# A change to a kernel

A Trainium2 kernel in raw Bass. Each change is traced through the code before it is run; then its result is given, and at the end why.

## The inputs

From the reference program:

~~~python
kernel_name = 'mk_cond_seq_d2_seqx_r4_9a159a'
~~~

The reference program's inputs, by name, type and shape:

~~~text
x: float32 [64, 64, 256]
cond_1024: float32 [64, 256]
mask_BxS_bf0: bool [64, 64]
L0_cond_Wqkv: float32 [256, 768]
L0_cond_Wproj: float32 [256, 256]
L0_cond_bproj: float32 [256]
L0_cond_W1: float32 [256, 1024]
L0_cond_b1: float32 [1024]
L0_cond_W2: float32 [1024, 256]
L0_cond_b2: float32 [256]
L0_cond_g1: float32 [256]
L0_cond_be1: float32 [256]
L0_cond_g2: float32 [256]
L0_cond_be2: float32 [256]
L0_cond_Wada: float32 [256, 1536]
L0_cond_bada: float32 [1536]
L1_cond_w_adaln1: float32 [512, 256]
L1_cond_b_adaln1: float32 [512]
L1_cond_w_adaln2: float32 [512, 256]
L1_cond_b_adaln2: float32 [512]
L1_cond_wq: float32 [256, 256]
L1_cond_bq: float32 [256]
L1_cond_wk: float32 [256, 256]
L1_cond_bk: float32 [256]
L1_cond_wv: float32 [256, 256]
L1_cond_bv: float32 [256]
L1_cond_wo: float32 [256, 256]
L1_cond_bo: float32 [256]
L1_cond_w1: float32 [1024, 256]
L1_cond_b1: float32 [1024]
L1_cond_w2: float32 [256, 1024]
L1_cond_b2: float32 [256]
~~~

## The kernel

This version passes the check below. Parts that the changes do not touch are left out, as marked.

~~~python
from contextlib import ExitStack
import numpy as np
import concourse.bass as bass
from concourse import mybir
F32 = mybir.dt.float32
F32R = mybir.dt.float32r
BF16 = mybir.dt.bfloat16
U8 = mybir.dt.uint8
ALU = mybir.AluOpType
ACT = mybir.ActivationFunctionType
AX = mybir.AxisListType
P = 128
NSEQ, S, D = 64, 64, 256
H, HD = 16, 16
MLP = 1024
BS = 8
NB = NSEQ // BS
BT = BS * S
NT = BT // P
KT = D // P
# ... lines 21 to 27 stand in the diff
MASKED = -1e30
SCALE = HD ** -0.5
COLS = {}
# ... lines 31 to 37 stand in the diff
class Step:
    def __init__(self, attn, mlp, nxt, before_attn=None, before_mlp=None, late=False):
        self.attn, self.mlp, self.nxt = attn, mlp, nxt
        self.before_attn, self.before_mlp, self.late = before_attn, before_mlp, late
def even_step(i):
    return Step((2 * i - 1, 0, i), (2 * i - 2, 1, i - 2), (2 * i, 1, i - 1), (1, i - 2), (0, i - 1))
# ... lines 44 to 54 stand in the diff
    step(odd_step(NB - 1, last=True))
    step(Step((2 * NB - 1, 1, NB - 1), (2 * NB - 2, 1, NB - 2), None, (1, NB - 2), (0, NB - 1)))
    step(Step(None, (2 * NB - 1, 1, NB - 1), None, (1, NB - 1), (1, NB - 2)))
def wait(eng, sem, value):
    if isinstance(value, int) and value <= 0:
        return
    eng.wait_ge(sem, value)
def build(nc, a, out):
    with ExitStack() as ctx:
        def sb(name, shape, dt=F32):
            return ctx.enter_context(nc.sbuf_tensor(name, shape, dt))
        def sem(name):
            return ctx.enter_context(nc.semaphore(name))
# ... lines 68 to 73 stand in the diff
        wqkv = [[sb(f"wqkv{l}_{part}", [P, KT, 3 * D], F32R) for part in ("hi", "lo")] for l in range(2)]
        wproj = [[sb(f"wproj{l}_{part}", [P, KT, D], F32R) for part in ("hi", "lo")] for l in range(2)]
        w1 = [[sb(f"w1_{l}_{part}", [P, KT, MLP], F32R) for part in ("hi", "lo")] for l in range(2)]
        w2 = [sb(f"w2_{l}", [P, MC, D]) for l in range(2)]
        mod_mul = sb("mod_mul", [P, 2, 2, KT, NSEQ])
        mod_add = sb("mod_add", [P, 2, 2, KT, NSEQ])
# ... lines 80 to 89 stand in the diff
        xn = sb("xn", [P, NT, D])
        xm = [sb(f"xm_{part}", [P, KT, BT], F32R) for part in ("hi", "lo")]
        gate_bias = sb("gate_bias", [P, 2, D])
        gate_a = sb("gate_a", [P, NT, D])
        stats_a_buf = sb("stats_a", [P, NT, 6])
# ... lines 95 to 103 stand in the diff
        recip = sb("recip", [P, 2, PP, 2])
        attn_n = sb("attn_n", [P, 2, PP, 2, HD])
        attnT = [sb(f"attnT_{part}", [P, KT, BT], F32R) for part in ("hi", "lo")]
# ... lines 107 to 112 stand in the diff
        ve_m = sb("ve_m", [P, NT])
        rstd_m = sb("rstd_m", [P, NT])
        hid = sb("hid", [P, MC, BT])
        gated_m = sb("gated_m", [P, 2, D])
        tmp_mod = sb("tmp_mod", [P, 2, BT])
        wada = hid[:, 0:6, :].rearrange("p a b -> p (a b)").rearrange("p (k n) -> p k n", k=KT)
        wad1 = probsT[:, :, :].rearrange("p k n -> p (k n)").rearrange("p (k n) -> p k n", k=KT)
# ... lines 120 to 133 left out
        bank_s = [ctx.enter_context(nc.psum_tensor(f"bank_s{i}", [P, 512], F32)) for i in range(2)]
        bank_t = [ctx.enter_context(nc.psum_tensor(f"bank_t{i}", [P, 512], F32)) for i in range(2)]
        bank_o = [ctx.enter_context(nc.psum_tensor(f"bank_o{i}", [P, 512], F32)) for i in range(2)]
        bank_l = [ctx.enter_context(nc.psum_tensor(f"bank_l{i}", [P, 512], F32)) for i in range(2)]
        q_bank, k_bank = (bank_t[0], bank_s[0]), (bank_t[1], bank_s[1])
        v_at = (bank_o[1][:, 0:D], bank_o[1][:, D:2 * D], bank_t[0][:, 0:D], bank_t[1][:, 0:D])
        gate_dram = nc.dram_tensor("gate_table", [2, NSEQ, D], F32, kind="Internal").ap()
        ident_loaded, const_loaded, cond_loaded, cols_loaded = sem("ident_loaded"), sem("const_loaded"), sem("cond_loaded"), sem("cols_loaded")
        bada_loaded = sem("bada_loaded")
        rows_loaded, wada_a_loaded, wada_loaded, wad1_loaded = sem("rows_loaded"), sem("wada_a_loaded"), sem("wada_loaded"), sem("wad1_loaded")
        wqkv_loaded, wproj_loaded, w1_loaded, w2_loaded = sems("wqkv_loaded"), sems("wproj_loaded"), sems("w1_loaded"), sems("w2_loaded")
        zeroed, setup_dve, setup_exp = sem("zeroed"), sem("setup_dve"), sem("setup_exp")
        bk_ready, pool_const = sem("bk_ready"), sem("pool_const")
        silu_ready, mods_done, gates_done, fold_done = sem("silu_ready"), sem("mods_done"), sem("gates_done"), sem("fold_done")
        tables_ready, gates_ready = sem("tables_ready"), sem("gates_ready")
        x_loaded, gate_a_loaded, gate_m_loaded = sem("x_loaded"), sem("gate_a_loaded"), sem("gate_m_loaded")
        pad_loaded, pad_ready = sem("pad_loaded"), sem("pad_ready")
        stored = sem("stored")
        stats_done_a, var_done_a, rstd_done_a, xn_done_a = sem("stats_done_a"), sem("var_done_a"), sem("rstd_done_a"), sem("xn_done_a")
        aggr_done_a = sem("aggr_done_a")
        xnT_done_a, mod_mul_a, mod_add_a = sem("xnT_done_a"), sem("mod_mul_a"), sem("mod_add_a")
        hi_done_a, lo_done_a, hi_done_m, lo_done_m = sem("hi_done_a"), sem("lo_done_a"), sem("hi_done_m"), sem("lo_done_m")
        wproj_hi, wproj_lo = sems("wproj_hi"), sems("wproj_lo")
        wqkv_hi, wqkv_lo, w1_hi, w1_lo = sems("wqkv_hi"), sems("wqkv_lo"), sems("w1_hi"), sems("w1_lo")
# ... lines 158 to 164 stand in the diff
        proj_done = sem("proj_done")
        res_a_ready, attn_out = sems("res_a_ready"), sems("attn_out")
        block1_ready = sem("block1_ready")
        proj_gated = sem("proj_gated")
        proj_read = [proj_gated, attn_out[1]]
        bias_a, bias_m = sem("gated_bias_a"), sem("gated_bias_m")
        stats_done_m, aggr_done_m, var_done_m, rstd_done_m, xn_done_m = sem("stats_done_m"), sem("aggr_done_m"), sem("var_done_m"), sem("rstd_done_m"), sem("xn_done_m")
        xnT_done_m, mod_mul_m, mod_add_m = sem("xnT_done_m"), sem("mod_mul_m"), sem("mod_add_m")
        up_done, gelu_done, down_done = sem("up_done"), sem("gelu_done"), sem("down_done")
        res_m_ready, mlp_out = sems("res_m_ready"), sems("mlp_out")
        down_gated = sem("down_gated")
# ... lines 176 to 179 left out
        def col(name, k=0):
            at = COLS[name][0] + k
            return cols[:, at:at + 1]
# ... lines 183 to 186 left out
        def _(sp):
            def load_x(b):
                sp.dma_start(attn_in(0, b)[:, :, :], x_v[b]).then_inc(x_loaded, 16)
            def load_gate(which, dst, b, loaded):
                for s in range(2):
                    src = gate_v[which, b, s]
                    sp.dma_start(dst[s * S:(s + 1) * S, :, :], src.unsqueeze(0).to_broadcast([S, NT, D])).then_inc(loaded, 8 * 2)
            def load_pad(at):
                sp.dma_start(pad_u8[:, :], a["pad"][bass.ds(at, BT)].unsqueeze(0).to_broadcast([P, BT])).then_inc(pad_loaded, 16)
            def load_stage(stages, name, loaded):
                for k in range(KT):
                    sp.dma_start(stages[k], a[name][k * P:(k + 1) * P, :]).then_inc(loaded, 16)
            wada_v = a["wada"].rearrange("(k p) n -> p k n", p=P)
            sp.dma_start(condT[:, :, :], a["condT"].rearrange("(k p) n -> p k n", p=P)).then_inc(cond_loaded, 16)
            load_x(0)
            sp.dma_start(wada[:, :, 0:2 * D], wada_v[:, :, 0:2 * D]).then_inc(wada_a_loaded, 16)
            sp.dma_start(cols[:, :], a["cols"]).then_inc(cols_loaded, 16)
            sp.dma_start(ident[:, :], a["ident"]).then_inc(ident_loaded, 16)
# ... lines 205 to 210 stand in the diff
            sp.dma_start(wad2, a["wad2"].rearrange("(k p) n -> p k n", p=P)).then_inc(wad1_loaded, 16)
            for l in range(2):
                load_stage(stage_wproj[l], f"wproj{l}", wproj_loaded[l])
                sp.dma_start(w2[l][:, :, :], a[f"w2_{l}"].rearrange("(k p) n -> p k n", p=P)).then_inc(w2_loaded[l], 16)
            sp.wait_ge(mods_done, 2)
            sp.wait_ge(gates_done, 1)
            load_stage(stage_w1[0], "w1_0", w1_loaded[0])
            load_stage(stage_wqkv[1], "wqkv1", wqkv_loaded[1])
            sp.wait_ge(gates_ready, 2)
            sp.dma_start(gate_dram.rearrange("g s d -> s g d"), gates[:, :, :]).then_inc(stored, 16)
            sp.wait_ge(stored, 16)
            load_gate(0, gate_a, 0, gate_a_loaded)
            load_gate(1, gate_m, 0, gate_m_loaded)
            sp.wait_ge(wqkv_lo[0], KT)
            sp.wait_ge(wproj_lo[1], KT)
# ... lines 226 to 229 left out
            def step(st):
# ... lines 231 to 233 left out
                if st.mlp:
                    _, lm, bm = st.mlp
# ... lines 236 to 260 left out
        def _(pe):
            seen = set()
            def first_use(sem_, value=16):
                if sem_.name not in seen:
                    seen.add(sem_.name)
                    pe.wait_ge(sem_, value)
            def norm_transposes(n, xn_done, done, banks, free):
                for part, tiles in enumerate(PARTS):
                    wait(pe, xn_done, NT * n + tiles.stop)
                    for k in range(KT):
                        if part == 0:
                            free(k)
                        for t in tiles:
                            mm = pe.transpose(banks[k][:, t * P:(t + 1) * P], xn[:, t, k * P:(k + 1) * P], ident[:, :])
                        if part == 1:
                            mm.then_inc(done, 1)
            def split_products(out_, lhs, rhs, hi_ready=None, rest_ready=None):
                terms = ((0, 0), (1, 0), (0, 1))
                passes = [(k, w, x) for k in range(KT) for w, x in terms[:2]] + [(k, *terms[2]) for k in range(KT)]
                for i, (k, w, x) in enumerate(passes):
# ... lines 281 to 284 left out
                    mm = pe.matmul(out_, lhs(k, w, x), rhs(k, w, x), start=(i == 0), stop=(i == len(passes) - 1))
                return mm
# ... lines 287 to 293 stand in the diff
                    if m_before[0] is not None:
                        lp, bp = m_before[0]
# ... lines 296 to 298 left out
            def qkv(n, l, st_mlp):
                first_use(wqkv_hi[l], KT)
                first_use(wqkv_lo[l], KT)
                wait(pe, mod_mul_a, KT * (n + 1))
                for j in range(KT):
                    for c, bank in enumerate((q_bank[j], k_bank[j])):
                        at = c * D + j * P
                        split_products(bank[:, :], lambda k, w, x: wqkv[l][w][:, k, at:at + P], lambda k, w, x: xm[x][:, k, :],
                                       *(((hi_done_a, KT * n), (lo_done_a, KT * (n + 1))) if j == c == 0 else ())).then_inc(qk_done, 1)
                if st_mlp:
# ... lines 309 to 334 stand in the diff
                if x < 2:
                    wait(pe, v_act, 8 * n + 6 + 2 * x)
                    wait(pe, v_dve, 8 * n + 6 + 2 * x)
                else:
                    wait(pe, probsT_ready, BS * n + x - 1)
                for i in range(4):
                    mm = pe.transpose(bank_t[x % 2][:, i * P:(i + 1) * P], probs[:, x % 4, i * P:(i + 1) * P], ident[:, :])
                mm.then_inc(probsT_done, 1)
            def pv(n, l, s, before):
                if isinstance(n, int) and n == 0 and s == 0:
                    pe.wait_ge(gates_ready, 2)
                wait(pe, probsT_ready, BS * n + s // 2 * 2 + 2)
                wait(pe, attnT_rest, BS * n + s - 1)
                if s % 2 == 0:
                    if s >= 2:
                        wait(pe, proj_read[l], NT * before[2] + s // 2)
# ... lines 351 to 360 stand in the diff
                first_use(wproj_lo[l], KT)
                wait(pe, attnT_ready, BS * n + 2 * t + 2)
                wait(pe, attnT_rest, BS * n + 2 * t + 1)
                split_products(bank_o[0][:, 0:D], lambda k, w, x: attnT[x][:, k, t * P:(t + 1) * P], lambda k, w, x: wproj[l][w][:, k, :],
                               rest_ready=(attnT_rest, BS * n + 2 * t + 2)).then_inc(proj_done, 1)
            def up(m, l, c):
                first_use(w1_hi[l], KT)
                first_use(w1_lo[l], KT)
                if c == 0:
                    wait(pe, mod_mul_m, KT * (m + 1))
                if c >= 2:
                    wait(pe, gelu_done, MC * m + c - 1)
                split_products(bank_l[c % 2][:, :], lambda k, w, x: w1[l][w][:, k, c * P:(c + 1) * P], lambda k, w, x: xm[x][:, k, :],
                               *(((hi_done_m, KT * m), (lo_done_m, KT * (m + 1))) if c == 0 else ())).then_inc(up_done, 1)
            def down(m, l, b, t, first=0, end=MC, alone=False):
                first_use(w2_loaded[l])
                bank = bank_l[t % 2] if not alone else bank_s[t % 2]
# ... lines 378 to 381 left out
                for c in range(first, end):
                    if alone and t == 0:
                        wait(pe, gelu_done, MC * m + c + 1)
                    mm = pe.matmul(bank[:, 0:D], hid[:, c, t * P:(t + 1) * P], w2[l][:, c, :], start=(c == 0), stop=(c == MC - 1))
                if end == MC:
                    mm.then_inc(down_done, 1)
            def mods(bank, weights, vec):
                for i, w in enumerate(weights):
                    for j in range(KT):
                        for k in range(KT):
                            o0 = (i * KT + j) * NSEQ
                            mm = pe.matmul(bank[:, o0:o0 + NSEQ], w[:, k, j * P:(j + 1) * P], vec[:, k, :], start=(k == 0), stop=(k == KT - 1))
                mm.then_inc(mods_done, 1)
            def mods_m0_and_gates():
# ... lines 396 to 398 left out
                for g, at in enumerate((2, 5)):
                    for k in range(KT):
                        mm = pe.matmul(bank_o[0][0:NSEQ, g * D:(g + 1) * D], siluT[:, k, :], wada[:, k, at * D:(at + 1) * D], start=(k == 0), stop=(k == KT - 1))
                mm.then_inc(gates_done, 1)
            def mods_l1_and_fold():
# ... lines 404 to 408 left out
                for part in range(2):
                    for k in range(KT):
                        mm = pe.matmul(bank_l[0][:, 0:D], bv_wide[:, k, :], wproj[1][part][:, k, :].bitcast(F32), start=(part == k == 0), stop=(part == 1 and k == KT - 1))
                mm.then_inc(fold_done, 1)
# ... lines 413 to 417 left out
            def step(st):
# ... lines 419 to 421 left out
                if st.attn:
                    n, l, b = st.attn
                    before = (*(st.before_attn or (None, None)), b)
# ... lines 425 to 431 stand in the diff
                    transposes_m(m)
                    for c in range(MC):
                        up(m, lm, c)
# ... lines 435 to 441 stand in the diff
                    for c in range(MC // 2):
# ... lines 443 to 463 stand in the diff
                        down(m, lm, bm, 1, 0, 4)
                    elif st.mlp:
                        down(m, lm, bm, 2, 4, 6)
                    for s in (2 * g - 2, 2 * g - 1):
                        attn_transpose(n, s)
                    if st.mlp and g == 1:
                        up(m, lm, 7)
# ... lines 471 to 501 left out
        def _(dve):
# ... lines 503 to 519 left out
            def modulate(n, l, b, norm, banks, xnT_done, mul, add, last=None, soon=False):
                if last:
                    wait(dve, *last)
                def times(k):
                    wait(dve, xnT_done, KT * n + k + 1)
                    src = banks[k][:, :].rearrange("p (s q) -> p s q", q=S)
# ... lines 526 to 558 left out
            def modulate_a(n, l, b, m=None, soon=False):
                modulate(n, l, b, 0, bank_s, xnT_done_a, mod_mul_a, mod_add_a, None if m is None else (lo_done_m, KT * (m + 1)), soon)
# ... lines 561 to 563 left out
                variances(m, part, stats_m, mv_m, ve_m, stats_done_m, aggr_done_m, var_done_m, xn_done_m)
            def normalise_mlp(m, l, b, n):
# ... lines 566 to 581 stand in the diff
                for e, name in enumerate(("even", "odd")):
                    if l == 0:
                        i = dve.tensor_scalar(kpar[:, 1, e, :], k_bank[1][:, :], col(name), None, ALU.mult)
                    else:
                        i = dve.tensor_scalar(kpar[:, 1, e, :], k_bank[1][:, :], col("bk", 1), col(name), ALU.add, ALU.mult)
                    i.then_inc(k_dve, 1)
            def values(n, t):
                wait(dve, v_done, NT * n + max(t + 1, 2))
# ... lines 590 to 628 stand in the diff
                    wait(dve, proj_done, NT * n)
                at = attnT[0][:, :, s * S:(s + 1) * S]
                dve.tensor_tensor(attnT[1][:, :, s * S:(s + 1) * S], bank_o[s % 2][:, OT0:OT0 + P].rearrange("p (k q) -> p k q", k=KT), at.bitcast(F32), ALU.subtract).then_inc(attnT_rest, 1)
            def add_projection(n, l, b, t):
                wait(dve, proj_done, NT * n + t + 1)
                if l == 0:
                    wait(dve, gate_a_loaded, 32 * (b + 1))
                    dve.tensor_tensor(gated_a[:, t % 2, :], bank_o[0][:, 0:D], gate_a[:, t, :], ALU.mult).then_inc(proj_gated, 1)
                    wait(dve, proj_gated, NT * b + t + 1)
                    src = gated_a[:, t % 2, :]
                else:
                    src = bank_o[0][:, 0:D]
                wait(dve, res_a_ready[l], NT * b + t + 1)
                if isinstance(n, int) and n == 1:
                    dve.tensor_tensor(src, src, attn_in(l, b)[:, t, :], ALU.add).then_inc(block1_ready, 1)
# ... lines 644 to 655 left out
            def add_down(m, l, b, t, banks=bank_l):
                wait(dve, down_done, NT * m + t + 1)
                if l == 0:
# ... lines 659 to 661 left out
                    src = gated_m[:, t % 2, :]
# ... lines 663 to 666 left out
                else:
                    src = banks[t % 2][:, 0:D]
# ... lines 669 to 679 left out
            for i, name in enumerate(("bada_sc_a", "bada_sc_m", "sc1_1", "sc2_1")):
                at = COLS[name][0]
# ... lines 682 to 702 left out
            def tables_l1_and_fold():
                dve.wait_ge(mods_done, 3)
                for norm, sh in enumerate(("sh1_1", "sh2_1")):
                    for k in range(KT):
                        sc_ps = bank_l[1][:, (2 * norm * KT + k) * NSEQ:(2 * norm * KT + k + 1) * NSEQ]
                        sh_ps = bank_l[1][:, ((2 * norm + 1) * KT + k) * NSEQ:((2 * norm + 1) * KT + k + 1) * NSEQ]
                        dve.tensor_scalar(mod_mul[:, 1, norm, k, :], sc_ps, col1[:, 4 + 2 * norm + k:5 + 2 * norm + k], None, ALU.add)
                        i = dve.tensor_scalar(mod_add[:, 1, norm, k, :], sh_ps, col(sh, k), None, ALU.add)
# ... lines 711 to 713 left out
                dve.tensor_tensor(row("bproj_1"), bank_l[0][:, 0:D], row("bproj_1"), ALU.add).then_inc(tables_ready, 1)
            dve.wait_ge(setup_dve, 6)
            dve.wait_ge(mods_done, 1)
            table_l0(0, "g1", "be1", "bada_sh_a")
            dve.wait_ge(tables_ready, 1)
# ... lines 719 to 725 stand in the diff
                    m, lm, bm = st.mlp
                if not st.attn:
                    normalise_mlp(m, lm, bm, m)
                    modulate(m, lm, bm, 1, bank_l, xnT_done_m, mod_mul_m, mod_add_m, soon=True)
                    rest(m, hi_done_m, lo_done_m)
                    for t in range(NT):
# ... lines 732 to 741 stand in the diff
                if st.mlp:
                    modulate(m, lm, bm, 1, bank_l, xnT_done_m, mod_mul_m, mod_add_m, (lo_done_a, KT * (n + 1)))
                for t in range(NT):
                    if st.mlp and t == 1:
                        rest(m, hi_done_m, lo_done_m)
# ... lines 747 to 754 stand in the diff
                def finish_mlp_tile(t):
                    add_down(m, lm, bm, t)
# ... lines 757 to 763 left out
                def finish_tiles(t):
                    for s in (2 * t, 2 * t + 1):
                        rest_attnT(n, s)
                    if t == 2 and st.nxt and not st.late:
                        normalise_a(*st.nxt, m if st.mlp else -1, (1,))
                    if t == 2 and st.nxt and st.nxt[1] == 1:
                        pad_mask(st.nxt[0], st.nxt[2])
                    if t == 3 and st.nxt and not st.late:
                        rest(st.nxt[0], hi_done_a, lo_done_a, (1,))
                    if st.mlp and t == 1:
                        finish_mlp_tile(0)
                    if t == 3 and st.late:
                        variances_a(st.nxt[0], 0)
                    if t == 3:
                        variances_m(n, 0)
                    add_projection(n, l, b, t)
                    if not both_l0:
                        tile_stats_m(n, l, b, t)
                    if t == 3 and st.late:
                        normalise_a(*st.nxt, m, (0,))
                    elif t == 3:
                        variances_m(n, 1)
# ... lines 786 to 806 stand in the diff
                divide(n, 7)
                if st.nxt and not st.late:
                    rest(st.nxt[0], hi_done_a, lo_done_a, (0,))
                finish_tiles(3)
# ... lines 811 to 814 left out
                    rest(st.nxt[0], hi_done_a, lo_done_a)
# ... lines 816 to 828 stand in the diff
                    bias = 0.0 if l == 0 else bk_par[:, e:e + 1]
                    act.activation(kpar[:, 0, e, :], k_bank[0][:, :], ACT.Identity, bias=bias, scale=col(name)).then_inc(k_act, 1)
            def values(n, t):
                wait(act, v_done, NT * n + max(t + 1, 2))
# ... lines 833 to 840 stand in the diff
            def read_probsT(n, s):
                wait(act, probsT_done, BS * n + s + 1)
                wait(act, pv_done, BS * n + s // 2 * 2)
                act.activation(probsT[:, s % 2, :], bank_t[s % 2][:, :], ACT.Copy).then_inc(probsT_ready, 1)
            def read_attnT(n, s):
                wait(act, attn_nT_done, BS * n + s + 1)
                if s == 0:
                    wait(act, proj_done, NT * n)
                act.activation(attnT[0][:, :, s * S:(s + 1) * S], bank_o[s % 2][:, OT0:OT0 + P].rearrange("p (k q) -> p k q", k=KT), ACT.Copy).then_inc(attnT_ready, 1)
# ... lines 850 to 852 left out
            def gelu(m, l, c):
                wait(act, up_done, MC * m + c + 1)
                if c == 0 and isinstance(m, int) and m == 0:
                    act.wait_ge(w1_lo[0], KT)
                    act.wait_ge(wqkv_lo[1], KT)
                    act.wait_ge(w1_lo[1], KT)
                elif c == 0:
                    wait(act, down_done, NT * m)
                act.activation(hid[:, c, :], bank_l[c % 2][:, :], ACT.Gelu, bias=col(f"b1_{l}", c)).then_inc(gelu_done, 1)
            def modulated_hi(n, add, hi, read=None):
                if read:
                    wait(act, *read)
                for k in range(KT):
                    wait(act, add, KT * n + k + 1)
                    act.activation(xm[0][:, k, :], tmp_mod[:, k, :], ACT.Copy).then_inc(hi, 1)
            def weights_hi(stages, w, loaded, hi):
                act.wait_ge(loaded, 16 * KT)
                for k in range(KT):
                    act.activation(w[0][:, k, :], stages[k], ACT.Copy).then_inc(hi, 1)
            act.wait_ge(cond_loaded, 16)
            act.activation(siluT[:, :, :], condT[:, :, :], ACT.Exp, scale=-1.0).then_inc(setup_exp, 1)
# ... lines 874 to 883 stand in the diff
                if not st.attn:
                    load_gelu()
                    modulated_hi(m, mod_add_m, hi_done_m)
                    for c in range(MC):
# ... lines 888 to 896 stand in the diff
                    for i in (1, 0):
                        weights_hi(stage_wproj[i], wproj[i], wproj_loaded[i], wproj_hi[i])
                if st.mlp:
                    modulated_hi(m, mod_add_m, hi_done_m, (v_done, NT * (n + 1)))
                    load_gelu()
                    for c in range(MC // 2):
                        gelu(m, lm, c)
# ... lines 904 to 916 stand in the diff
                        gelu(m, lm, 7)
# ... lines 918 to 933 left out
        def _(pool):
            def rstd(n, part, ve, out_, var, xn_done, done):
                at = slice(PARTS[part].start, PARTS[part].stop)
# ... lines 937 to 943 left out
            def residual(l, b, kind, xn_done, count):
                x, gate, loaded, ready, gated, bias = ((attn_in(l, b), gate_a, gate_a_loaded, res_a_ready, bias_a, row(f"bproj_{l}")) if kind == "a" else
# ... lines 946 to 949 left out
                for t in range(NT):
                    if l == 0:
                        pool.tensor_tensor(gate_bias[:, t % 2, :], gate[:, t, :], bias, ALU.mult).then_inc(gated, 1)
                        wait(pool, gated, NT * b + t + 1)
                    pool.tensor_tensor(x[:, t, :], x[:, t, :], gate_bias[:, t % 2, :] if l == 0 else bias, ALU.add).then_inc(ready[l], 1)
            def weights_rest(stages, w, hi, lo):
                for k in range(KT):
# ... lines 957 to 972 stand in the diff
            def step(st):
                if st.mlp:
                    m, lm, bm = st.mlp
# ... lines 976 to 996 left out
def by_pair_parity(w):
    w = np.asarray(w)
    return w.reshape(PP, 2, 2 * HD, -1).transpose(1, 0, 2, 3).reshape(w.shape)
def kernel(**inputs):
    import concourse.bacc as bacc
    from concourse.bass_utils import run_bass_kernel_spmd
    v = {k: np.asarray(x) for k, x in inputs.items()}
    L0 = {k[8:]: x for k, x in v.items() if k.startswith("L0_cond_")}
# ... lines 1005 to 1010 stand in the diff
        "bada_sc_a": bada[1], "bada_sh_a": bada[0], "bada_sc_m": bada[4], "bada_sh_m": bada[3], "b1_0": L0["b1"],
# ... lines 1012 to 1017 stand in the diff
    arrays = {
        "x": v["x"].reshape(NSEQ * S, D),
        "pad": v["mask_BxS_bf0"].reshape(-1),
        "condT": v["cond_1024"].T,
# ... lines 1022 to 1028 stand in the diff
        "wqkv0": L0["Wqkv"], "wqkv1": np.concatenate([L1["wq"].T, L1["wk"].T, L1["wv"].T], axis=1),
        "wproj0": by_pair_parity(L0["Wproj"]), "wproj1": by_pair_parity(L1["wo"].T),
# ... lines 1031 to 1033 left out
    arrays = {k_: np.ascontiguousarray(x) for k_, x in arrays.items()}
# ... lines 1035 to 1040 left out
~~~

## The check

Each version is built for the chip and then run in the instruction-level simulator with its race detector on. The run must end, and the outputs must be finite and agree with the reference within bounds. A version can fail by a data race, a semaphore race, a deadlock, NaN or inf, wrong values, a read of memory that it has not written, or a refusal by the build. The simulator fills memory that was never written with NaN and refuses most reads of bytes that still belong to an earlier tile.

## Change 1, to the kernel above

~~~diff
--- before.py
+++ after.py
@@ -21,7 +21,7 @@
 MC = MLP // P
 PAIRS = P // (2 * HD)
 PP = H // 4
-VW = 4 * HD + 2
+VW = 2 * HD + 2
 OT0 = 384
 PARTS = (range(0, NT - 1), range(NT - 1, NT))
 EPS = 1e-5
@@ -31,7 +31,7 @@
 for _name, _n in (("g1", 2), ("be1", 2), ("g2", 2), ("be2", 2), ("bada_sc_a", 2), ("bada_sh_a", 2),
                   ("bada_sc_m", 2), ("bada_sh_m", 2), ("b1_0", 8), ("sc1_1", 2), ("sh1_1", 2),
                   ("sc2_1", 2), ("sh2_1", 2), ("bq", 2), ("bk", 2), ("bv", 2), ("b1_1", 8),
-                  ("even", 1), ("odd", 1)):
+                  ("even", 1), ("odd", 1), ("pair0", 1), ("pair1", 1)):
     COLS[_name] = (sum(n for _, n in COLS.values()), _n)
 NCOLS = sum(n for _, n in COLS.values())
 ROWS = ("bproj_0", "bproj_1", "b2_0", "b2_1")
@@ -44,11 +44,13 @@
 def odd_step(i, last=False):
     nxt = (2 * i + 1, 1, i) if last else (2 * i + 1, 0, i + 1)
     return Step((2 * i, 1, i - 1), (2 * i - 1, 0, i), nxt, (0, i), (1, i - 2), late=last)
+def n_pad(n):
+    return NB - 1 if n == 2 * NB - 1 else n // 2 - 1
 def schedule(eng, step):
     step(Step((0, 0, 0), None, (1, 0, 1)))
     step(Step((1, 0, 1), (0, 0, 0), (2, 1, 0), (0, 0), None, late=True))
     step(Step((2, 1, 0), (1, 0, 1), (3, 0, 2), (0, 1), (0, 0)))
-    with eng.Fori(2, NB - 1) as i:
+    for i in range(2, NB - 1):
         step(even_step(i))
         step(odd_step(i))
     step(even_step(NB - 1))
@@ -68,6 +70,7 @@
         def sems(name):
             return [sem(f"{name}_l0"), sem(f"{name}_l1")]
         ident = sb("ident", [P, P])
+        ident_bf = sb("ident_bf", [P, P], BF16)
         causal = sb("causal", [P, S], BF16)
         cols = sb("cols", [P, NCOLS])
         rows = sb("rows", [P, len(ROWS), D])
@@ -80,10 +83,10 @@
         carrier = sb("carrier", [P, 1])
         gelu_carrier = sb("gelu_carrier", [P, 1])
         bk_par = sb("bk_par", [P, 2])
+        bq_par = sb("bq_par", [P, 2])
         half_neg = sb("half_neg", [P, NT])
         condT = sb("condT", [P, KT, NSEQ])
         siluT = sb("siluT", [P, KT, NSEQ])
-        table_tmp = sb("table_tmp", [P, KT, NSEQ])
         col1 = sb("col1", [P, 8])
         x_in = [sb("x_in", [P, NT, D]), sb("x_mid", [P, NT, D])]
         x_attn = [sb(f"x_attn{l}", [P, NT, D]) for l in range(2)]
@@ -95,9 +98,9 @@
         mv_a = sb("mv_a", [P, NT, 2])
         ve_a = sb("ve_a", [P, NT])
         rstd_a = sb("rstd_a", [P, NT])
-        qexp = sb("qexp", [P, KT, BS, 2, S])
+        qsel = sb("qsel", [P, KT, 2, BT])
         kpar = sb("kpar", [P, KT, 2, BT])
-        vals = sb("vals", [P, BS, PP, VW])
+        vals = sb("vals", [P, BS, PP, 2, VW])
         probs = sb("probs", [P, 4, H // 2 * S])
         probsT = sb("probsT", [P, 2, H // 2 * S])
         row_max = sb("row_max", [P, 2, H // 2])
@@ -107,6 +110,7 @@
         gated_a = sb("gated_a", [P, 2, D])
         pad_u8 = sb("pad_u8", [P, BT], U8)
         pad_bf = sb("pad_bf", [P, BT], BF16)
+        table_tmp = pad_bf[:, 0:2 * KT * NSEQ].bitcast(F32).rearrange("p (k n) -> p k n", k=KT)
         gate_m = sb("gate_m", [P, NT, D])
         stats_m = sb("stats_m", [P, NT, 6])
         mv_m = sb("mv_m", [P, NT, 2])
@@ -158,7 +162,7 @@
         qk_done, v_done = sem("qk_done"), sem("v_done")
         q_act, q_dve, k_act, k_dve = sem("q_by_act"), sem("q_by_dve"), sem("k_by_act"), sem("k_by_dve")
         v_act, v_dve = sem("v_by_act"), sem("v_by_dve")
-        scores_done, masked, max_done, shifted, probs_ready = sem("scores_done"), sem("masked"), sem("max_done"), sem("shifted"), sem("probs_ready")
+        scores_done, max_done, shifted, probs_ready = sem("scores_done"), sem("max_done"), sem("shifted"), sem("probs_ready")
         probsT_done, probsT_ready, pv_done, recip_done = sem("probsT_done"), sem("probsT_ready"), sem("pv_done"), sem("recip_done")
         attn_n_ready, attn_nT_done, attnT_ready = sem("attn_n_ready"), sem("attn_nT_done"), sem("attnT_ready")
         attnT_rest = sem("attnT_rest")
@@ -205,6 +209,7 @@
             load_stage(stage_wqkv[0], "wqkv0", wqkv_loaded[0])
             sp.dma_start(wada[:, :, 2 * D:], wada_v[:, :, 2 * D:]).then_inc(wada_loaded, 16)
             sp.dma_start(causal[:, :], a["causal"]).then_inc(const_loaded, 16)
+            sp.dma_start(ident_bf[:, :], a["ident_bf"]).then_inc(const_loaded, 16)
             sp.dma_start(rows[:, :, :], a["rows"].unsqueeze(0).to_broadcast([P, len(ROWS), D])).then_inc(rows_loaded, 16)
             sp.dma_start(bada_gates, a["bada_gates"].unsqueeze(0).to_broadcast([NSEQ, 2, D])).then_inc(bada_loaded, 16)
             sp.dma_start(wad1, a["wad1"].rearrange("(k p) n -> p k n", p=P)).then_inc(wad1_loaded, 16)
@@ -287,7 +292,7 @@
             def transposes_a(n, after_step=None):
                 def free(k):
                     if after_step is not None:
-                        wait(pe, masked, BS * after_step + 7 + k)
+                        wait(pe, shifted, BS * after_step + 7 + k)
                 norm_transposes(n, xn_done_a, xnT_done_a, bank_s, free)
             def transposes_m(m):
                 def free(k):
@@ -309,26 +314,36 @@
                     transposes_m(st_mlp[0])
                 for t in range(NT):
                     if t == 2:
-                        wait(pe, q_act, 6 * n + 3)
-                        wait(pe, q_dve, 2 * n + 1)
+                        wait(pe, q_act, 2 * n + 2)
                     if t == 3:
                         wait(pe, k_act, 2 * n + 2)
                     split_products(v_at[t], lambda k, w, x: xm[x][:, k, t * P:(t + 1) * P], lambda k, w, x: wqkv[l][w][:, k, 2 * D:3 * D]).then_inc(v_done, 1)
-            def scores(n, g):
+            def scores(n, l, g):
                 if g == 0:
-                    wait(pe, q_act, 6 * n + 6)
+                    wait(pe, q_act, 2 * n + 2)
                     wait(pe, q_dve, 2 * n + 2)
                     wait(pe, k_act, 2 * n + 2)
                     wait(pe, k_dve, 2 * n + 2)
+                    if l == 1:
+                        wait(pe, pad_ready, n_pad(n) + 1)
+                    else:
+                        first_use(const_loaded, 32)
                 else:
-                    wait(pe, masked, BS * n + 2 * g)
+                    wait(pe, shifted, BS * n + 2 * g)
+                if l == 0:
+                    mask = causal[:, :].unsqueeze(1).to_broadcast([P, H // 2, S])
+                else:
+                    mask = pad_bf[:, g * P:(g + 1) * P].rearrange("p (s k) -> p s k", s=2).unsqueeze(2).to_broadcast([P, 2, H // 4, S])
+                for u in range(2):
+                    dst = bank_s[u][:, :].rearrange("p (x k) -> p x k", k=S) if l == 0 else bank_s[u][:, :].rearrange("p (s x k) -> p s x k", s=2, k=S)
+                    pe.matmul(dst, ident_bf[:, :], mask, start=True, stop=False)
                 for s in (2 * g, 2 * g + 1):
                     for j in range(KT):
                         for u in range(2):
-                            r, at = slice(u * S, (u + 1) * S), (s % 2 * KT + j) * P
-                            mm = pe.matmul(bank_s[u][:, at:at + P].rearrange("p (e k) -> p e k", e=2), qexp[r, j, s, :, :].rearrange("p a q -> p (a q)"),
-                                           kpar[r, j, :, s * S:(s + 1) * S], start=True, stop=True)
-                            if s % 2 and j == KT - 1:
+                            r, at, last = slice(u * S, (u + 1) * S), (s % 2 * KT + j) * P, s % 2 == 1 and j == KT - 1
+                            mm = pe.matmul(bank_s[u][:, at:at + P].rearrange("p (e k) -> p e k", e=2), qsel[r, j, :, s * S:(s + 1) * S],
+                                           kpar[r, j, :, s * S:(s + 1) * S], start=False, stop=last)
+                            if last:
                                 mm.then_inc(scores_done, 1)
             def probs_transposes(n, x):
                 wait(pe, probs_ready, BS * n + x + 1)
@@ -351,10 +366,11 @@
                     elif before[0] is not None:
                         wait(pe, proj_read[before[0]], NT * (before[1] + 1))
                 for pp in range(PP):
-                    mm = pe.matmul(bank_o[s % 2][:, pp * VW:(pp + 1) * VW], probsT[:, pp % 2, (s % 2 * KT + pp // 2) * P:(s % 2 * KT + pp // 2 + 1) * P], vals[:, s, pp, :], start=True, stop=True)
+                    for a in range(2):
+                        mm = pe.matmul(bank_o[s % 2][a * S:(a + 1) * S, pp * VW:(pp + 1) * VW], probsT[:, pp % 2, (s % 2 * KT + pp // 2) * P + a * S:(s % 2 * KT + pp // 2) * P + (a + 1) * S], vals[:, s, pp, a, :], start=True, stop=True)
                 mm.then_inc(pv_done, 1)
             def attn_transpose(n, s):
-                wait(pe, attn_n_ready, 16 * n + 2 * s + 2)
+                wait(pe, attn_n_ready, BS * n + s + 1)
                 pe.transpose(bank_o[s % 2][:, OT0:OT0 + P], attn_n[:, s % 2, :, :, :].rearrange("p a e d -> p (a e d)"), ident[:, :]).then_inc(attn_nT_done, 1)
             def project(n, l, t):
                 first_use(wproj_hi[l], KT)
@@ -425,7 +441,7 @@
                     qkv(n, l, st.mlp)
                     if isinstance(n, int) and n == 0:
                         mods_m0_and_gates()
-                        pe.wait_ge(zeroed, 4)
+                        pe.wait_ge(zeroed, 3)
                 if st.mlp:
                     m, lm, bm = st.mlp
                 if not st.attn:
@@ -435,7 +451,7 @@
                     for t in range(NT):
                         down(m, lm, bm, t, alone=True)
                     return
-                scores(n, 0)
+                scores(n, l, 0)
                 if isinstance(n, int) and n == 0:
                     mods_l1_and_fold()
                 if st.mlp:
@@ -443,21 +459,19 @@
                         up(m, lm, c)
                 for g in range(1, BS // 2):
                     if g == 1:
-                        scores(n, 1)
-                    if st.mlp and g == 1:
-                        up(m, lm, 4)
-                    if st.mlp and g > 1:
-                        scores(n, g)
-                    for s in (2 * g - 2, 2 * g - 1):
-                        probs_transposes(n, s)
+                        scores(n, l, 1)
+                        if st.mlp:
+                            up(m, lm, 4)
+                    for x in (2 * g - 2, 2 * g - 1):
+                        probs_transposes(n, x)
+                    if g < 3:
+                        scores(n, l, g + 1)
                     if st.mlp and g == 1:
                         up(m, lm, 5)
                     elif st.mlp:
                         down(m, lm, bm, 0 if g == 2 else 2, 0, MC if g == 2 else 4)
                     for s in (2 * g - 2, 2 * g - 1):
                         pv(n, l, s, before)
-                    if g < 3 and not st.mlp:
-                        scores(n, g + 1)
                     if st.mlp and g == 1:
                         up(m, lm, 6)
                     elif st.mlp and g == 2:
@@ -566,16 +580,14 @@
                 wait(dve, xnT_done_a, KT * (n + 1))
                 for part in range(2):
                     normalise(m, part, attn_to(l, b), mv_m, rstd_m, rstd_done_m, xn_done_m)
-            def queries(n, l, j):
-                wait(dve, qk_done, 4 * n + 2 * j + 1)
+            def queries(n, l):
+                wait(dve, qk_done, 4 * n + 3)
                 wait(dve, scores_done, BS * n)
-                for pr in (3,):
-                    r = slice(32 * pr, 32 * pr + 32)
-                    dst, src = qexp[r, j, :, pr % 2, :], q_bank[j][r, :].rearrange("p (s q) -> p s q", q=S)
+                for x, name in enumerate(("pair0", "pair1")):
                     if l == 0:
-                        i = dve.tensor_copy(dst, src)
+                        i = dve.tensor_scalar(qsel[:, 1, x, :], q_bank[1][:, :], col(name), None, ALU.mult)
                     else:
-                        i = dve.tensor_scalar(dst, src, cols[r, COLS["bq"][0] + j:COLS["bq"][0] + j + 1], None, ALU.add)
+                        i = dve.tensor_scalar(qsel[:, 1, x, :], q_bank[1][:, :], col("bq", 1), col(name), ALU.add, ALU.mult)
                     i.then_inc(q_dve, 1)
             def keys(n, l):
                 wait(dve, qk_done, 4 * n + 4)
@@ -590,39 +602,27 @@
                 wait(dve, pv_done, BS * n)
                 src = v_at[t][S:2 * S, :].rearrange("p (a b e d) -> p a b e d", a=PP, b=2, e=2)
                 for e in range(2):
-                    dst = vals[e * S:(e + 1) * S, 2 * t + 1, :, 0:4 * HD].rearrange("p a (b e d) -> p a b e d", b=2, e=2)
-                    dve.tensor_copy(dst[:, :, :, e, :], src[:, :, :, e, :]).then_inc(v_dve, 1)
+                    dst = vals[e * S:(e + 1) * S, 2 * t + 1, :, :, e * HD:(e + 1) * HD]
+                    dve.tensor_copy(dst, src[:, :, :, e, :]).then_inc(v_dve, 1)
             def pad_mask(n, b):
                 wait(dve, pad_loaded, 16 * (b + 1))
-                wait(dve, masked, BS * n)
+                wait(dve, scores_done, BS * n)
                 dve.tensor_scalar(pad_bf[:, :], pad_u8[:, :], MASKED, None, ALU.mult).then_inc(pad_ready, 1)
-            def shift(n, l, b, s):
-                at = probs[:, s % 4, :].rearrange("p (g k) -> p g k", k=S)
-                if l == 1 and s == 0:
-                    wait(dve, pad_ready, b + 1)
-                wait(dve, scores_done, BS * n + s + 1)
-                wait(dve, probsT_done, BS * n + s - 3)
-                if l == 0:
-                    dst, src = at, bank_s[s % 2][:, :].rearrange("p (g k) -> p g k", k=S)
-                    mask = causal[:, :].unsqueeze(1).to_broadcast([P, H // 2, S])
-                else:
-                    dst, src = (x.rearrange("p (s g k) -> p s g k", s=2, k=S) for x in (probs[:, s % 4, :], bank_s[s % 2][:, :]))
-                    mask = pad_bf[:, s // 2 * P:(s // 2 + 1) * P].rearrange("p (s k) -> p s k", s=2).unsqueeze(2).to_broadcast([P, 2, H // 4, S])
-                dve.tensor_tensor(dst, src, mask, ALU.add).then_inc(masked, 1)
-                wait(dve, masked, BS * n + s + 1)
-                dve.tensor_reduce(row_max[:, s % 2, :], at, AX.X, ALU.max).then_inc(max_done, 1)
-                wait(dve, max_done, BS * n + s + 1)
-                dve.tensor_tensor(at, at, row_max[:, s % 2, :].unsqueeze(2).to_broadcast([P, H // 2, S]), ALU.subtract).then_inc(shifted, 1)
+            def shift(n, x):
+                at, src = (y.rearrange("p (g k) -> p g k", k=S) for y in (probs[:, x % 4, :], bank_s[x % 2][:, :]))
+                wait(dve, scores_done, BS * n + x + 1)
+                dve.tensor_reduce(row_max[:, x % 2, :], src, AX.X, ALU.max).then_inc(max_done, 1)
+                wait(dve, max_done, BS * n + x + 1)
+                wait(dve, probsT_done, BS * n + x - 3)
+                dve.tensor_tensor(at, src, row_max[:, x % 2, :].unsqueeze(2).to_broadcast([P, H // 2, S]), ALU.subtract).then_inc(shifted, 1)
             def divide(n, s):
                 bank = bank_o[s % 2][:, 0:PP * VW].rearrange("p (a w) -> p a w", a=PP)
                 wait(dve, pv_done, BS * n + s + 1)
-                dve.reciprocal(recip[:, s % 2, :, :], bank[:, :, 4 * HD:4 * HD + 2]).then_inc(recip_done, 1)
+                dve.reciprocal(recip[:, s % 2, :, :], bank[:, :, 2 * HD:2 * HD + 2]).then_inc(recip_done, 1)
                 wait(dve, recip_done, BS * n + s + 1)
                 wait(dve, attn_nT_done, BS * n + s - 1)
-                for b in range(2):
-                    r = slice(b * S, (b + 1) * S)
-                    src = bank[r, :, b * 2 * HD:(b + 1) * 2 * HD].rearrange("p a (e d) -> p a e d", e=2)
-                    dve.tensor_tensor(attn_n[r, s % 2, :, :, :], src, recip[r, s % 2, :, :].unsqueeze(3).to_broadcast([S, PP, 2, HD]), ALU.mult).then_inc(attn_n_ready, 1)
+                src = bank[:, :, 0:2 * HD].rearrange("p a (e d) -> p a e d", e=2)
+                dve.tensor_tensor(attn_n[:, s % 2, :, :, :], src, recip[:, s % 2, :, :].unsqueeze(3).to_broadcast([P, PP, 2, HD]), ALU.mult).then_inc(attn_n_ready, 1)
             def rest_attnT(n, s):
                 wait(dve, attnT_ready, BS * n + s + 1)
                 if s == 0:
@@ -719,7 +719,7 @@
             modulate_a(0, 0, 0, soon=True)
             dve.wait_ge(const_loaded, 16)
             rest(0, hi_done_a, lo_done_a)
-            dve.wait_ge(zeroed, 4)
+            dve.wait_ge(zeroed, 3)
             def step(st):
                 m = None
                 if st.mlp:
@@ -732,10 +732,9 @@
                         add_down(m, lm, bm, t, bank_s)
                     return
                 n, l, b = st.attn
-                queries(n, l, 0)
                 if st.mlp:
                     normalise_mlp(m, lm, bm, n)
-                queries(n, l, 1)
+                queries(n, l)
                 keys(n, l)
                 if isinstance(n, int) and n == 1:
                     dve.wait_ge(tables_ready, 4)
@@ -747,8 +746,8 @@
                     values(n, t)
                 if isinstance(n, int) and n == 0:
                     table_m0_and_gates()
-                shift(n, l, b, 0)
-                shift(n, l, b, 1)
+                shift(n, 0)
+                shift(n, 1)
                 if isinstance(n, int) and n == 0:
                     tables_l1_and_fold()
                 both_l0 = st.mlp and lm == l == 0
@@ -786,21 +785,19 @@
                     if st.mlp and t > 0:
                         finish_mlp_tile(t)
                 for g in range(1, BS // 2):
-                    if g == 1 or st.mlp:
-                        shift(n, l, b, 2 * g)
-                        shift(n, l, b, 2 * g + 1)
+                    if g == 1:
+                        shift(n, 2)
+                        shift(n, 3)
+                    if g < 3:
+                        shift(n, 2 * g + 2)
+                        shift(n, 2 * g + 3)
                     divide(n, 2 * g - 2)
                     divide(n, 2 * g - 1)
-                    if g < 3 and not st.mlp:
-                        shift(n, l, b, 2 * g + 2)
-                        finish_tiles(g - 1)
-                        shift(n, l, b, 2 * g + 3)
                     if g == 2 and st.nxt and not st.late:
                         stats_a(*st.nxt)
                     if g == 3 and st.nxt and not st.late:
                         normalise_a(*st.nxt, m if st.mlp else -1, (0,))
-                    if g == 3 or st.mlp:
-                        finish_tiles(g - 1)
+                    finish_tiles(g - 1)
                 if st.nxt and not st.late:
                     modulate_a(*st.nxt, m)
                 divide(n, 6)
@@ -816,13 +813,12 @@
             schedule(dve, step)
         @block.scalar
         def _(act):
-            def queries(n, l, j):
-                wait(act, qk_done, 4 * n + 2 * j + 1)
+            def queries(n, l):
+                wait(act, qk_done, 4 * n + 1)
                 wait(act, scores_done, BS * n)
-                for pr in (0, 1, 2):
-                    r = slice(32 * pr, 32 * pr + 32)
-                    bias = 0.0 if l == 0 else cols[r, COLS["bq"][0] + j:COLS["bq"][0] + j + 1]
-                    act.activation(qexp[r, j, :, pr % 2, :], q_bank[j][r, :].rearrange("p (s q) -> p s q", q=S), ACT.Identity, bias=bias).then_inc(q_act, 1)
+                for x, name in enumerate(("pair0", "pair1")):
+                    bias = 0.0 if l == 0 else bq_par[:, x:x + 1]
+                    act.activation(qsel[:, 0, x, :], q_bank[0][:, :], ACT.Identity, bias=bias, scale=col(name)).then_inc(q_act, 1)
             def keys(n, l):
                 wait(act, qk_done, 4 * n + 2)
                 for e, name in enumerate(("even", "odd")):
@@ -833,8 +829,8 @@
                 wait(act, pv_done, BS * n)
                 src = v_at[t][0:S, :].rearrange("p (a b e d) -> p a b e d", a=PP, b=2, e=2)
                 for e in range(2):
-                    dst = vals[e * S:(e + 1) * S, 2 * t, :, 0:4 * HD].rearrange("p a (b e d) -> p a b e d", b=2, e=2)
-                    act.activation(dst[:, :, :, e, :], src[:, :, :, e, :], ACT.Copy).then_inc(v_act, 1)
+                    dst = vals[e * S:(e + 1) * S, 2 * t, :, :, e * HD:(e + 1) * HD]
+                    act.activation(dst, src[:, :, :, e, :], ACT.Copy).then_inc(v_act, 1)
             def exps(n, s):
                 wait(act, shifted, BS * n + s + 1)
                 act.activation(probs[:, s % 4, :], probs[:, s % 4, :], ACT.Exp, scale=SCALE).then_inc(probs_ready, 1)
@@ -874,10 +870,12 @@
             act.wait_ge(cols_loaded, 16)
             for e, name in enumerate(("even", "odd")):
                 act.activation(bk_par[:, e:e + 1], col("bk"), ACT.Identity, scale=col(name)).then_inc(bk_ready, 1)
+            for x, name in enumerate(("pair0", "pair1")):
+                act.activation(bq_par[:, x:x + 1], col("bq"), ACT.Identity, scale=col(name)).then_inc(bk_ready, 1)
             weights_hi(stage_wqkv[0], wqkv[0], wqkv_loaded[0], wqkv_hi[0])
             modulated_hi(0, mod_add_a, hi_done_a)
-            act.wait_ge(bk_ready, 2)
-            act.wait_ge(zeroed, 4)
+            act.wait_ge(bk_ready, 4)
+            act.wait_ge(zeroed, 3)
             def step(st):
                 if st.mlp:
                     m, lm, bm = st.mlp
@@ -888,9 +886,8 @@
                         gelu(m, lm, c)
                     return
                 n, l, b = st.attn
-                queries(n, l, 0)
+                queries(n, l)
                 keys(n, l)
-                queries(n, l, 1)
                 for t in range(NT):
                     values(n, t)
                 if isinstance(n, int) and n == 0:
@@ -904,13 +901,21 @@
                 exps(n, 0)
                 exps(n, 1)
                 for g in range(1, BS // 2):
+                    if g == 1:
+                        exps(n, 2)
+                        if st.mlp:
+                            gelu(m, lm, 4)
                     read_probsT(n, 2 * g - 2)
                     read_probsT(n, 2 * g - 1)
-                    exps(n, 2 * g)
-                    exps(n, 2 * g + 1)
+                    if g == 1:
+                        exps(n, 3)
+                        if st.mlp:
+                            gelu(m, lm, 5)
+                    if g < 3:
+                        exps(n, 2 * g + 2)
+                        exps(n, 2 * g + 3)
                     if st.mlp and g == 1:
-                        for c in (4, 5, 6):
-                            gelu(m, lm, c)
+                        gelu(m, lm, 6)
                     read_attnT(n, 2 * g - 2)
                     read_attnT(n, 2 * g - 1)
                     if st.mlp and g == 1:
@@ -957,16 +962,15 @@
                     pool.wait_ge(hi, k + 1)
                     pool.tensor_tensor(w[1][:, k, :], stages[k], w[0][:, k, :].bitcast(F32), ALU.subtract).then_inc(lo, 1)
             pool.memset(half_neg[:, :], -0.5).then_inc(pool_const, 1)
-            pool.memset(vals[:, :, :, :], 0.0).then_inc(zeroed, 1)
+            pool.memset(vals[:, :, :, :, :], 0.0).then_inc(zeroed, 1)
             pool.wait_ge(pool_const, 1)
             for part in range(2):
                 rstd_attn(0, part)
             weights_rest(stage_wqkv[0], wqkv[0], wqkv_hi[0], wqkv_lo[0])
-            pool.memset(qexp[:, :, :, :, :], 0.0).then_inc(zeroed, 1)
-            pool.wait_ge(zeroed, 2)
+            pool.wait_ge(zeroed, 1)
             for e in range(2):
-                pool.memset(vals[e * S:(e + 1) * S, :, :, 4 * HD + e:4 * HD + e + 1], 1.0).then_inc(zeroed, 1)
-            pool.wait_ge(zeroed, 4)
+                pool.memset(vals[e * S:(e + 1) * S, :, :, :, 2 * HD + e:2 * HD + e + 1], 1.0).then_inc(zeroed, 1)
+            pool.wait_ge(zeroed, 3)
             for l in (1, 0):
                 weights_rest(stage_wproj[l], wproj[l], wproj_hi[l], wproj_lo[l])
             pool.wait_ge(rows_loaded, 16)
@@ -1005,6 +1009,7 @@
     L1 = {k[8:]: x for k, x in v.items() if k.startswith("L1_cond_")}
     f32 = np.float32
     even = (np.arange(P) // HD % 2 == 0).astype(f32)
+    pair0 = (np.arange(P) // (2 * HD) % 2 == 0).astype(f32)
     bada, ad1, ad2 = L0["bada"].reshape(6, D), L1["b_adaln1"].reshape(2, D), L1["b_adaln2"].reshape(2, D)
     vectors = {
         "g1": L0["g1"], "be1": L0["be1"], "g2": L0["g2"], "be2": L0["be2"],
@@ -1012,6 +1017,7 @@
         "sc1_1": ad1[0], "sh1_1": ad1[1], "sc2_1": ad2[0], "sh2_1": ad2[1],
         "bq": L1["bq"], "bk": L1["bk"], "bv": by_pair_parity(L1["bv"]), "b1_1": L1["b1"],
         "even": even, "odd": np.where(even > 0, f32(0), f32(1)),
+        "pair0": pair0, "pair1": np.where(pair0 > 0, f32(0), f32(1)),
     }
     bf16 = mybir.dt.np(BF16)
     q, k = np.arange(P)[:, None] % S, np.arange(S)[None, :]
@@ -1022,7 +1028,7 @@
         "cols": np.concatenate([layer_columns(vectors[name]) for name in COLS], axis=1),
         "rows": np.stack([L0["bproj"], L1["bo"], L0["b2"], L1["b2"]]),
         "bada_gates": np.stack([bada[2], bada[5]]),
-        "ident": np.eye(P, dtype=f32),
+        "ident": np.eye(P, dtype=f32), "ident_bf": np.eye(P).astype(bf16),
         "causal": np.where(k <= q, 0.0, MASKED).astype(bf16),
         "wada": L0["Wada"],
         "wad1": L1["w_adaln1"].T, "wad2": L1["w_adaln2"].T,
~~~

### Trace

1. Hunks in order.
- `VW` goes from 66 to 34.
- `COLS` gains `pair0` and `pair1`, so `cols` grows by 2 columns.
- `n_pad` is new and `Fori` becomes `range(2, NB - 1)`.
- `ident_bf` and `bq_par` are new; `table_tmp` becomes a view of `pad_bf`; `qexp` becomes `qsel`; `vals` becomes [P, 8, 4, 2, 34].
- `masked` is gone.
- SP adds a DMA of `ident_bf` on `const_loaded`.
- PE: `transposes_a` waits on `shifted`, the `q_act` counts change, `scores` puts the mask into PSUM, `pv` uses two column halves, the `attn_n_ready` count changes, and the group loop is reordered.
- DVE: `queries`, `values`, `pad_mask`, `shift` and `divide` change, and so does the loop.
- ACT: `queries`, `values`, `bq_par` and the exp/gelu order change.
- Pool: the `qexp` memset is removed and `zeroed` totals 3.
- Host: new arrays for the new columns and identity.

2. Space. `vals` goes from 8448 to 8704 bytes, `ident_bf` adds 256, `cols` and `bq_par` add 16, and `table_tmp` gives back 512. `qsel` and `qexp` are both 8192. The net growth is about 16 bytes. Lines 120 to 133 are left out, so the full total cannot be formed.

3. `table_tmp` over `pad_bf`: 256 bf16 elements make 128 fp32, which splits into k=2, n=64. The first `pad_mask` is called in step n=1, for `nxt` (2, 1, 0). Before it, DVE passes `dve.wait_ge(tables_ready, 4)`, so the table work is over. No overlap.

4. Banks. `q_bank, k_bank = (bank_t[0], bank_s[0]), (bank_t[1], bank_s[1])` unpacks so that q_bank[1] is bank_s[0] and k_bank[0] is bank_t[1]. Does V tile 2 overwrite bank_t[0] too early? Its reader is ACT `queries`, two increments, and the wait is `q_act, 2 * n + 2`. Tile 3 overwrites bank_t[1], read by ACT `keys`, with `k_act, 2 * n + 2`. The two bank_s readers are DVE, and `scores` at g=0 waits for q_dve and k_dve at 2n+2. `qk_done` is raised in the order q0, k0, q1, k1, so waits 1, 2, 3 and 4 match.

5. Query values. `qsel[:, j, x]` is (q + bq) times pair parity. For u=0, rows 0 to 63 hold pairs 0 and 1; x=0 keeps the first 32 rows and x=1 the next 32. That equals the old zero-filled expansion. ACT computes scale·q + `bq_par`, which is (q + bq)·pair. `act.wait_ge(bk_ready, 4)` covers both pairs of writes. All of `qsel` is written, so losing its memset is harmless.

6. Mask in PSUM. Per bank one `start=True` matmul covers 512 columns on 128 partitions, then four `start=False` products add into disjoint 128-column parts. The PSUM page of the Trainium skill says a first matmul clears the bank's bits and sets those it writes, and later ones accumulate, so the sum is scores plus mask. Mask columns are (s, j, e, k), matching `(s % 2 * KT + j) * P`. The value -1e30 times identity zeros is finite. The stationary operand [64, 2, 64] is strided but stays inside each partition.

7. Counts. `scores_done` reaches 8n+2g+1 after u=0 and +2 after u=1; `shift` waits for x+1. The next overwrite waits for `shifted` at 8n+2g. `transposes_a` waits for 7 and 8, for x=6 and x=7. For pad: n=2 waits 1, n=4 waits 2, n=14 waits 7, n=15 waits 8. `pad_mask` waits for all scores of the previous step before overwriting.

8. `pv`. Output rows a·64 take probsT columns a·64 and `vals[..., a, :]`, N=34, up to column 136, below OT0=384. Different column tiles in one bank are allowed. The sum columns are 32 and 33, read by `2 * HD:2 * HD + 2`. One `attn_n_ready` per sequence matches `BS * n + s + 1`. Values agree with the old diagonal blocks.

9. Deadlock, g=1 with an MLP. PE: scores(1), up4, transposes 0 and 1, scores(2), up5, pv 0 and 1, up6, attention transposes, up7. ACT: exps 2, gelu4, probsT 0 and 1, exps 3, gelu5, exps 4 and 5, gelu6, attnT 0 and 1, gelu7. gelu5 needs up5, behind scores(2), which needs `shifted` 4; DVE gives that from scores(1). shift(4) needs scores(2) and `probsT_done` 1, both earlier on PE. up6 needs gelu4. At g=2, scores(3) needs shifted 6, issued before `finish_tiles(0)`. shift(6) follows that tile; its projection must precede pv(2) by `proj_read`. `exps` covers 0 to 7 once each. At g=3 there are no scores and no shifts left. No cycle appears in the printed lines.

10. `const_loaded`. SP now issues `sp.dma_start(causal[:, :], a["causal"]).then_inc(const_loaded, 16)` and directly `sp.dma_start(ident_bf[:, :], a["ident_bf"]).then_inc(const_loaded, 16)`, with nothing between. PE waits for 32, which is the full sum. But DVE still has `dve.wait_ge(const_loaded, 16)` after `modulate_a(0, 0, 0, soon=True)`. Which increments satisfy 16? The DMA page of the Trainium skill says a semaphore collects per-engine increments, that completion is not FIFO per issuing engine, and that two DMAs in flight on one semaphore can jointly meet an intermediate threshold. So 16 can come from causal, from ident_bf, or from a mixture. Nothing orders the second DMA after this wait.

11. Does any data depend on that wait? DVE no longer reads `causal`, so no wrong byte follows. The wait is nonetheless one that different increments can meet. Are partial waits on other setup semaphores printed? `wqkv_loaded` is awaited at 16·KT, the gates at 32(b+1), and `wada_a_loaded` is separate from `wada_loaded`; none is awaited in the middle of an in-flight pair in the printed setup. This one is new.

12. `zeroed`: one memset of `vals`, then two of ones, total 3. Pool waits for 1 before the ones. PE, DVE and ACT wait for 3. Closed.

13. Weighing. Values, slots and queue order hold in what is printed. The fault is the leftover DVE wait at 16 on a semaphore that two unordered DMAs now raise to 32, met during setup before any attention step. It holds on every schedule as an ambiguity, though it is harmless to data. The forecast is a semaphore race on `const_loaded`; the remaining doubt is whether the detector treats two DMAs of one queue as ordered.

Verdict before the run: it fails with a semaphore race (chance of passing: 32 in 100).

### Result

The version was refused by the build.

~~~text
AssertionError: matmul: the stationary operand (lhsT) lowers to [[2048, 64], [512, 2], [1, 64]], which must be a [K, M] pattern with exactly one free dimension (got 3 dims including the partition dim); slice or rearrange lhsT so its free dims merge (the compiler back end: "RHS AP can only have one free dimension")
  line 514, in _: schedule(pe, step)
  line 50, in schedule: step(Step((0, 0, 0), None, (1, 0, 1)))
  line 454, in step: scores(n, l, 0)
  line 344, in scores: mm = pe.matmul(bank_s[u][:, at:at + P].rearrange("p (e k) -> p e k", e=2), qsel[r, j, :, s * S:(s + 1) * S],
~~~

## Trying a fix

The build refuses the stationary operand in `scores` because it has two free dimensions: 2 of step 512 and 64 of step 1. The change declares `qsel` as `[P, KT, 2, BT]`, so each pair half spans BT = 512 elements, a partition row is 2·2·512 = 2048, and one sequence takes 64 from each half. Old `qexp` kept the halves adjacent per sequence and merged them. A repair must supply 128 adjacent elements per sequence: restore that order and split the query writes by sequence; the space stays 8192 bytes. Flattening at the matmul alone cannot merge a 512 step. The other printed stationary operands have one free dimension. Separately, steps 10 and 11 hold: the DVE wait at 16 on `const_loaded` may mix two unordered DMAs, so it becomes 32.

~~~diff
--- before.py
+++ after.py
@@ -99,5 +99,5 @@
         ve_a = sb("ve_a", [P, NT])
         rstd_a = sb("rstd_a", [P, NT])
-        qsel = sb("qsel", [P, KT, 2, BT])
+        qsel = sb("qsel", [P, KT, BS, 2, S])
         kpar = sb("kpar", [P, KT, 2, BT])
         vals = sb("vals", [P, BS, PP, 2, VW])
@@ -342,5 +342,5 @@
                         for u in range(2):
                             r, at, last = slice(u * S, (u + 1) * S), (s % 2 * KT + j) * P, s % 2 == 1 and j == KT - 1
-                            mm = pe.matmul(bank_s[u][:, at:at + P].rearrange("p (e k) -> p e k", e=2), qsel[r, j, :, s * S:(s + 1) * S],
+                            mm = pe.matmul(bank_s[u][:, at:at + P].rearrange("p (e k) -> p e k", e=2), qsel[r, j, s, :, :].rearrange("p a q -> p (a q)"),
                                            kpar[r, j, :, s * S:(s + 1) * S], start=False, stop=last)
                             if last:
@@ -586,7 +586,7 @@
                 for x, name in enumerate(("pair0", "pair1")):
                     if l == 0:
-                        i = dve.tensor_scalar(qsel[:, 1, x, :], q_bank[1][:, :], col(name), None, ALU.mult)
+                        i = dve.tensor_scalar(qsel[:, 1, :, x, :], q_bank[1][:, :].rearrange("p (s q) -> p s q", q=S), col(name), None, ALU.mult)
                     else:
-                        i = dve.tensor_scalar(qsel[:, 1, x, :], q_bank[1][:, :], col("bq", 1), col(name), ALU.add, ALU.mult)
+                        i = dve.tensor_scalar(qsel[:, 1, :, x, :], q_bank[1][:, :].rearrange("p (s q) -> p s q", q=S), col("bq", 1), col(name), ALU.add, ALU.mult)
                     i.then_inc(q_dve, 1)
             def keys(n, l):
@@ -718,5 +718,5 @@
             dve.wait_ge(tables_ready, 1)
             modulate_a(0, 0, 0, soon=True)
-            dve.wait_ge(const_loaded, 16)
+            dve.wait_ge(const_loaded, 32)
             rest(0, hi_done_a, lo_done_a)
             dve.wait_ge(zeroed, 3)
@@ -819,5 +819,5 @@
                 for x, name in enumerate(("pair0", "pair1")):
                     bias = 0.0 if l == 0 else bq_par[:, x:x + 1]
-                    act.activation(qsel[:, 0, x, :], q_bank[0][:, :], ACT.Identity, bias=bias, scale=col(name)).then_inc(q_act, 1)
+                    act.activation(qsel[:, 0, :, x, :], q_bank[0][:, :].rearrange("p (s q) -> p s q", q=S), ACT.Identity, bias=bias, scale=col(name)).then_inc(q_act, 1)
             def keys(n, l):
                 wait(act, qk_done, 4 * n + 2)
~~~

The pair and query dimensions now have steps 64 and 1 and merge into 128 columns in the same (pair, query) order. Both writers cover all of `qsel`, with unchanged counts and space. The wait at 32 takes both constant DMAs, neither of which waits on DVE. The remaining risk is what the refusal hid: the broadcast mask operand, the accumulation group whose `stop` falls on only the last product, the split `pv` halves and the reordered loops. The traced counts favour a pass. Chance of passing: 72 in 100.

The patched version failed with a data race.

~~~text
RaceCondition: Serialization hazard (Pool instruction with Q7 core 4 writing SBUF partitions 64-79 then Pool instruction with Q7 core 0 writing SBUF partitions 64-79): the earlier instruction is Pool instruction #11 and engine Pool is only synchronized with Pool instructions through #6 when the current instruction issues; two Q7 cores both reading, or both writing, the same 16 SBUF partitions at the same time can corrupt data and hang the Pool engine (seen on trn2 hardware). Make the Pool engine wait for the earlier instruction's completion before it issues the current one.
Earlier instruction:
I-12624 :  PL TensorTensor wait:S[wqkv_hi_l0]>=2 out=[dt.float32r@wqkv0_lo_set+768:[[1536, 128], [1, 768]]] in=[dt.float32@x_attn1_set:[[1024, 128], [1, 768]], dt.float32@wqkv0_hi_set+768:[[1536, 128], [1, 768]]] op=AluOpType.subtract  update:S[wqkv_lo_l0]++1
Current instruction:
[cut]
~~~

### A second try, on top of the first

The first refusal is gone; the race it hid now shows. The earlier instruction, #11, is `weights_rest` at k=1: its printed wait is `wqkv_hi_l0` at 2 and it raises `wqkv_lo_l0`. It uses 128 partitions, so core 4 has 64-79. The current instruction is cut; the fitting one is the e=1 ones memset of `vals[e * S:(e + 1) * S, ...]`: starting at partition 64, it gives 64-79 to core 0. Before the change, Pool waited for the `qexp` memset, issued after `weights_rest`. The change removed it and lowered the wait to `zeroed` 1, met by the `vals` memset issued before #11. A repair needs #11 complete: wait for `wqkv_lo[0]` at KT = 2, keeping the `zeroed` wait. Afterwards `zeroed` 3 covers both halves before the next 128-partition work.

~~~diff
--- before.py
+++ after.py
@@ -969,4 +969,5 @@
             weights_rest(stage_wqkv[0], wqkv[0], wqkv_hi[0], wqkv_lo[0])
             pool.wait_ge(zeroed, 1)
+            pool.wait_ge(wqkv_lo[0], KT)
             for e in range(2):
                 pool.memset(vals[e * S:(e + 1) * S, :, :, :, 2 * HD + e:2 * HD + e + 1], 1.0).then_inc(zeroed, 1)
~~~

Both increments of `wqkv_lo[0]` come from Pool instructions already issued, so the wait cannot deadlock, and no other increment is printed. It orders #11 and the Pool work before it ahead of the half-height memsets, which write disjoint partitions. No total or byte changes. The run stopped in setup, so PSUM accumulation, the mask operand and the reordered loops are still unproven in simulation, though their build passed; they carry most of the doubt. Chance of passing: 74 in 100.

The patched version passed the check.

The run confirms that both faults are gone in the simulator; the patched version was not run on a chip. The added Pool wait cures the race, since it orders the weight subtractions before the `e=1` memset. It also holds back the `e=0` memset, which keeps its cores on their own partitions, so that overlap is given up. Raising the `const_loaded` wait to 32 was never tested alone. The first try said that a repair must supply 128 adjacent elements per sequence, which is too strict: two products of 64 columns, one for each pair half, would also give each stationary operand one free dimension.

## Why change 1 failed

The builder's rule decides the first fault: the stationary operand of a plain matmul such as this one must have exactly one free dimension once the free dimensions that can merge have merged. The layout of `qexp` and its flattened slice kept that rule before the change.

The second fault rests on a hazard of the Pool engine. The GPSIMD page of the Trainium skill says that a core starts the next instruction as soon as its own share is finished, so program order does not keep the cores apart. A full-height Pool instruction followed by one that starts at partition 64 therefore needs a completion wait or an explicit drain between them where both read, or both write, the shared partitions. The `qexp` memset and `pool.wait_ge(zeroed, 2)` gave that wait as a side effect of the zero fill.

On a chip. The build refuses this version, so no program exists and nothing reaches a chip.

The trace in hindsight. Step 6 had the first fault in hand: "The stationary operand [64, 2, 64] is strided but stays inside each partition." It checked bounds and not whether the dimensions merge. The removed `.rearrange("p a q -> p (a q)")` was the hint. Step 5 compared the values of `qsel` with those of `qexp`, not the layouts, and called losing the memset harmless because all of `qsel` is written.

That memset had a second role. Step 12 added up the increments of `zeroed` and wrote "Closed", without asking which earlier Pool work the old wait at 2 had covered. The forecast of the first try missed this too.

Steps 10, 11 and 13 forecast a semaphore race from `dve.wait_ge(const_loaded, 16)`. By the rule for partial counts the reasoning holds, because the second DMA's increments are ordered neither after the wait nor after those counted. The build stopped before any simulation, and the first try raised the wait to 32, so no run tested it. Step 13 was wrong to name it as the fault that decides the run.

To carry over. When a change alters the layout or slice of a matmul's stationary operand, write out its [step, count] pairs and check that the free dimensions merge into one. When it removes an instruction or lowers a wait, list the earlier work which that wait also covered.
